# A change to a kernel

A Trainium2 kernel in raw Bass. Each change is traced through the code before it is run; then its result is given, and at the end why.

## The inputs

From the reference program:

~~~python
kernel_name = 'mk_vit_tower_d1_tok_img768_r4_92568a'
~~~

The reference program's inputs, by name, type and shape:

~~~text
x: float32 [16, 3, 64, 64]
L0_tok_W0: float32 [64, 48]
L0_tok_b0: float32 [64]
L0_tok_W1: float32 [64, 192]
L0_tok_b1: float32 [64]
L0_tok_W2: float32 [64, 768]
L0_tok_b2: float32 [64]
L0_tok_Wf: float32 [192, 192]
L0_tok_bf: float32 [192]
L0_tok_idx0: int32 [4096]
L0_tok_idx1: int32 [1024]
L0_tok_idx2: int32 [256]
L0_attn_w_inp: float32 [1, 192, 576]
L0_attn_b_inp: float32 [576]
L0_attn_w_out: float32 [1, 192, 192]
L0_attn_b_out: float32 [192]
L0_attn_omega: float32 [16, 16]
L0_ffn_v_w: float32 [192]
L0_ffn_v_b: float32 []
L0_ffn_gate_w: float32 [192, 8]
L0_ffn_gate_b: float32 [8]
L0_ffn_w1: float32 [8, 192, 768]
L0_ffn_b1: float32 [8, 768]
L0_ffn_w2: float32 [8, 768, 192]
L0_ffn_b2: float32 [8, 192]
L0_ffn_out_w: float32 [2, 192]
L0_ffn_out_b: float32 [192]
L0_ffn_bk_scale: float32 [192]
~~~

## The kernel

This version passes the check below. Parts that the changes do not touch are left out, as marked.

~~~python
from contextlib import ExitStack
import numpy as np
import concourse.bass as bass
from concourse import mybir
F32, F32R, BF16 = mybir.dt.float32, mybir.dt.float32r, mybir.dt.bfloat16
U32, I32 = mybir.dt.uint32, mybir.dt.int32
ALU = mybir.AluOpType
ACT = mybir.ActivationFunctionType
AX = mybir.AxisListType.X
P = 128
B, T, D = 16, 256, 192
NT = B * T // P
TJ = T // P
KH = D // 2
EMB = 64
H, DH, NF = 12, 16, 16
HW = NF + 1
# ... lines 18 to 20 left out
HC = H // 2
NE, FF = 8, 768
GP = 5 * (NE + 1)
TW = 2 * P
REGION = B * T + TW
NSLOT = NE * REGION + TW
XW = D + EMB
NTILE = (2 * B * T + NE * (TW - 1)) // TW
# ... lines 29 to 43 left out
def wait_apart(eng, sem, value):
    eng.wait_ge(sem, value)
    eng.nop(nofuse=True)
def tokens_block(nc, a, keep, c, h_dram, x2_dram, tbl_dram):
    with ExitStack() as ctx:
        sb = lambda n, s, d=F32: ctx.enter_context(nc.sbuf_tensor("t_" + n, s, d))
        sem = lambda n: ctx.enter_context(nc.semaphore(n))
        ident_r, ew1 = keep["ident_r"], keep
        ident, made = ident_r[:].bitcast(F32), sb("made", [P, P])
        lent = keep["w2s"][:].rearrange("p n u d -> p (n u d)").bitcast(F32)
        at = [0]
# ... lines 55 to 63 left out
        t1 = borrow(96, B, 2, 64)
# ... lines 65 to 70 left out
        w1 = sb("w1", [96, 2, EMB])
        w2 = sb("w2", [48, 16, EMB])
        bias = sb("bias", [P, 3])
        up2 = sb("up2", [P, TJ, 16])
        top = sb("top", [P, B, EMB])
        wf02 = sb("wf02", [P, D])
# ... lines 77 to 86 stand in the diff
        raw = hs.rearrange("p b j d -> p (b j d)").rearrange("p (n r f) -> p n r f", n=2, r=RING)
        raw_a, raw_b = raw[:, 0], raw[:, 1]
        bank = [ctx.enter_context(nc.psum_tensor(f"tk{i}", [P, 512], F32)) for i in range(8)]
        idx_in, params_in, up1_in, top_in = sem("idx_in"), sem("params_in"), sem("up1_in"), sem("top_in")
        got1, got2, got0 = sem("got1"), sem("got2"), [sem(f"got0_{t}") for t in range(TJ)]
        const_ready, zeros_ready = sem("ident_ready"), sem("zeros_ready")
# ... lines 93 to 105 stand in the diff
        def wait_out(eng, *which):
            for par in range(2):
                n = [number[g] for g in which if number[g] % 2 == par]
                if n:
                    eng.wait_ge(group_out[par], max(n) // 2 + 1)
        @block.sync
        def _(sp):
            sp.dma_start(idx[:], a["idx"].bitcast(U32)).then_inc(idx_in, 16)
            for dst, src in ((w2[:], a["w2"]), (w1[:], a["w1"]), (bias[:], a["tok_b"]), (up2[:], a["up2"]),
                             (wf02[0:EMB], a["wf"][0:EMB]), (wf02[EMB:P], a["wf"][2 * EMB:]),
                             (wf1[0:EMB], a["wf"][EMB:2 * EMB]), (wf1[EMB:EMB + 1], a["bf"])):
                sp.dma_start(dst, src).then_inc(params_in, 16)
            sp.dma_start(top[0:EMB], a["w0_b0"].unsqueeze(1).broadcast_to([EMB, B, EMB])).then_inc(top_in, 16)
            sp.dma_start(fine[EMB:P], a["up1"].unsqueeze(1).broadcast_to([EMB, B, T])).then_inc(up1_in, 16)
            sp.wait_ge(pads_ready, 3)
            sp.dma_start(tbl_dram.rearrange("(p n) c -> p (n c)", p=P), pads[:].rearrange("p n c -> p (n c)")).then_inc(pads_out, 16)
            sp.dma_start(x2_dram[B * T:].rearrange("(j p) c -> p j c", j=2), no_row[:].unsqueeze(1).broadcast_to([P, 2, XW])).then_inc(pads_out, 16)
            of_expert = lambda rows, e: a["ew1"][rows, 2 * e:2 * e + 2].rearrange("k u f -> k (u f)")
            for e in range(NE):
                if e == RING:
                    sp.wait_ge(omega_zero, 1)
# ... lines 127 to 133 stand in the diff
                    sp.wait_ge(w1_low, 2 * (e - RING + 1))
                sp.dma_start(raw_a[:, e % RING], of_expert(slice(0, P), e)).then_inc(raw_in[e % RING], 16)
                for r in (0, EMB):
                    sp.dma_start(raw_b[r:r + EMB, e % RING], of_expert(slice(P, D), e)).then_inc(raw_in[e % RING], 16)
            h_half = h_dram.rearrange("p b (j d) -> p b j d", j=TJ)
            for t in range(TJ):
                for q in range(B // 4):
# ... lines 141 to 143 left out
                    if t and q == 1:
                        sp.wait_ge(h_out[0], 16 * (B // 4))
                        sp.wait_ge(h_out[1], 16)
                        sp.dma_start(c["hb"][:, 0], h_half[:, 0]).then_inc(c["h_in"], 16)
            sp.wait_ge(pads_out, 32)
        @block.gpsimd
        def _(pool):
            nc.gpsimd.memset(made[:], 0.0).then_inc(const_ready, 1)
            pool.wait_ge(const_ready, 1)
            nc.gpsimd.affine_select(out=made[:], in_=made[:], compare_op=ALU.not_equal, fill=1.0, base=0,
                                    pattern=[[-1, P]], channel_multiplier=1).then_inc(const_ready, 1)
            pool.wait_ge(const_ready, 2)
            nc.gpsimd.tensor_copy(ident_r[:], made[:]).then_inc(const_ready, 1)
            nc.gpsimd.iota(pad_id[:], [[1, NSLOT // P]], base=0, channel_multiplier=NSLOT // P).then_inc(pad_id_ready, 1)
# ... lines 158 to 166 left out
            nc.gpsimd.memset(top[EMB:P], 0.0).then_inc(zeros_ready, 1)
            pool.wait_ge(zeros_ready, 1)
            nc.gpsimd.memset(o1[EMB:EMB + 1], 1.0).then_inc(zeros_ready, 1)
# ... lines 170 to 180 left out
            g.iota(c["eight"][:], [[1, NE]], base=0, channel_multiplier=0,
                   allow_small_or_imprecise_dtypes=True).then_inc(const_made, 1)
            g.iota(c["region"][:], [[REGION, NE]], base=0, channel_multiplier=0,
                   allow_small_or_imprecise_dtypes=True).then_inc(const_made, 1)
# ... lines 185 to 188 left out
            g.affine_select(out=causal[:], in_=causal[:], compare_op=ALU.is_ge, fill=0.0, base=0,
                            pattern=[[1, P]], channel_multiplier=-1).then_inc(const_shaped, 1)
            g.affine_select(out=before[:], in_=before[:], compare_op=ALU.is_gt, fill=0.0, base=0,
                            pattern=[[1, P]], channel_multiplier=-1).then_inc(const_shaped, 1)
            g.affine_select(out=block_mask[:], in_=block_mask[:], compare_op=ALU.is_ge, fill=0.0, base=0,
                            pattern=[[-NF, HC], [0, VW]], channel_multiplier=1).then_inc(const_shaped, 1)
            g.affine_select(out=own_head[:, 0:1], in_=own_head[:, 0:1], compare_op=ALU.is_gt, fill=0.0, base=half,
                            pattern=[[0, 1]], channel_multiplier=-1).then_inc(const_shaped, 1)
            g.affine_select(out=own_head[:, 1:2], in_=own_head[:, 1:2], compare_op=ALU.is_ge, fill=0.0, base=-half,
                            pattern=[[0, 1]], channel_multiplier=1).then_inc(const_shaped, 1)
            pool.wait_ge(const_shaped, 5)
            g.affine_select(out=block_mask[:], in_=block_mask[:], compare_op=ALU.is_gt, fill=0.0, base=NF,
                            pattern=[[NF, HC], [0, VW]], channel_multiplier=-1).then_inc(const_cut, 1)
            pool.wait_ge(const_cut, 1)
        @block.tensor
        def _(pe):
            pe.wait_ge(const_ready, 3)
            for n, (what, k) in enumerate(groups):
                ps = bank[n % 8]
# ... lines 208 to 220 left out
                elif what == "p2":
# ... lines 222 to 224 left out
                    for j in range(16):
                        last = pe.matmul(ps[EMB:P, 0:B * 16], w2[:, j], v[:, j % 2, j // 2], start=j == 0, stop=j == 15)
                elif what == "p1":
                    wait_out(pe, ("t1", 2), ("t1", 3))
# ... lines 229 to 239 stand in the diff
                        wait_out(pe, ("p2", 0), ("p1", 0), ("p1", 1))
                        pe.wait_ge(top_in, 16)
                        pe.wait_ge(zeros_ready, 2)
                    for m in range(2):
                        b, cut = 2 * k + m, slice(m * D, (m + 1) * D)
                        pe.matmul(ps[0:EMB, cut], top[:, b], wf02[:], start=True, stop=True)
                        last = pe.matmul(ps[EMB:P, cut], o1[:, b * 64:(b + 1) * 64], wf1[:], start=True, stop=True)
# ... lines 247 to 253 left out
                else:
                    t, n2 = k // 8, k % 8
                    if k == 0:
                        pe.wait_ge(up1_in, 16)
                    wait_out(pe, ("t0", 4 * t + n2 // 2), ("mix", n2))
                    for m in range(2):
# ... lines 260 to 267 stand in the diff
                ps = bank[n % 8]
                for e in weights_before.get((what, k), ()):
                    weights(e)
                if what == "t1" and k == par and par == 0:
                    eng.wait_ge(got1, 16 * 8)
                    copy(r1[:], g1[:].rearrange("p j b q -> p b j q")).then_inc(regrouped1, 1)
                if what == "t0" and k % 4 == (par - number[("t0", k - k % 4)]) % 2:
                    t, half = k // 4, slice(8 * par, 8 * par + 8)
                    if t == 0:
                        eng.wait_ge(params_in, 16 * 8)
                        copy(r0[:, par, :, 48:], up2[:, par].unsqueeze(1).broadcast_to([P, B, 16])).then_inc(up2_spread, 1)
                    eng.wait_ge(got0[t], 16 * 16)
                    copy(r0[:, t, half, 0:48].rearrange("p b (j e) -> p b j e", e=3),
                         g0[:, t].rearrange("p j (b e) -> p b j e", e=3)[:, half]).then_inc(regrouped0, 1)
                eng.wait_ge(group_done, n + 1)
                if what == "t2":
                    ins = copy(t2[:, 2 * k:2 * k + 2].rearrange("q b j p -> q (b j p)"), ps[0:48, :])
                elif what == "t1":
                    ins = copy(t1[:, 4 * k:4 * k + 4].rearrange("q b j p -> q (b j p)"), ps[0:96, :])
                elif what == "p2":
                    eng.wait_ge(params_in, 16 * 8)
                    eng.wait_ge(zeros_ready, 1)
                    ins = add_bias(top[EMB:P, :, 48:], ps[EMB:P, 0:B * 16].rearrange("e (b t) -> e b t", b=B), bias[EMB:P, 2:3])
                elif what == "p1":
# ... lines 292 to 298 stand in the diff
                    t, n4 = k // 4, k % 4
                    ins = copy(fine[0:EMB, 4 * n4:4 * n4 + 4, t * P:(t + 1) * P], ps[0:EMB, :].rearrange("q (b p) -> q b p", b=4))
                else:
                    t, n2 = k // 8, k % 8
                    if k < 2:
                        eng.wait_ge(w1_low, 2 * NE)
                    ins = copy(hs[:, 2 * n2:2 * n2 + 2, t], ps[:, 0:2 * D].rearrange("p (b d) -> p b d", b=2))
                ins.then_inc(group_out[par], 1)
        @block.vector
        def _(dve):
            dve.memset(omega, 0.0).then_inc(omega_zero, 1)
            dve.wait_ge(pad_id_ready, 1)
            dve.tensor_scalar(pads[:, :, 0].bitcast(I32), pad_id[:], TW - 1, B * T, ALU.bitwise_and, ALU.bitwise_or).then_inc(pads_ready, 1)
# ... lines 312 to 314 left out
            def low_parts(e):
                dve.wait_ge(w1_high, 2 * e + 1)
                dve.tensor_tensor(w1l[:, e], raw_a[:, e % RING], w1h[:, e].bitcast(F32), ALU.subtract).then_inc(w1_low, 1)
                dve.wait_ge(w1_high, 2 * e + 2)
                dve.tensor_tensor(w1s[EMB:P, e], raw_b[EMB:P, e % RING], w1s[EMB:P, e].bitcast(F32), ALU.subtract
                                  ).then_inc(w1_low, 1)
# ... lines 321 to 333 stand in the diff
                act.wait_ge(raw_in[e % RING], 48 * (e // RING + 1))
# ... lines 335 to 342 stand in the diff
    w2s = keep["w2s"]
    out_tokens = out[0:B * T].rearrange("(b j p) d -> b p j d", j=TJ, p=P)
    x2_tokens = x2_dram[0:B * T].rearrange("(b j p) d -> b p j d", j=TJ, p=P)
    NP = H // 2
    CF = HC * NF
    CV = HC * VW
    with ExitStack() as ctx:
        sb = lambda n, s, d=F32: ctx.enter_context(nc.sbuf_tensor("a_" + n, s, d))
        raw = sb("raw", [P, UT, D])
        ps = lambda n, s: ctx.enter_context(nc.psum_tensor("a_" + n, s, F32))
        sem = lambda n: ctx.enter_context(nc.semaphore(n))
        causal, before, ones, block_mask, own_head = (c[n] for n in ("causal", "before", "ones", "block_mask", "own_head"))
        eps_col, eight, region, minus_half, entry = (c[n] for n in ("eps_col", "eight", "region", "minus_half", "entry"))
        wqkv, w_out, w_gate, h_out = c["wqkv"], c["w_out"], c["w_gate"], c["h_out"]
# ... lines 357 to 364 stand in the diff
        feat = [sb(f"feat{j}", [P, 2 * H, NF]) for j in range(TJ)]
        split = [sb(f"split{j}", [P, 2 * H, 3, NF], F32R) for j in range(TJ)]
        values = sb("values", [P, 2, TJ * H + 1, VW])
        qb_t = sb("qb_t", [CF, NP, TJ, 2, P], F32R)
        kf_t = sb("kf_t", [CF, NP, T], F32R)
# ... lines 370 to 374 left out
        att = sb("att", [P, TJ, D])
# ... lines 376 to 378 left out
        xn2_t = sb("xn2_t", [KH + 1, 2, T])
        best, where = sb("best", [P, TJ, NE]), sb("where", [P, TJ, NE], U32)
        gap, prob, total = sb("gap", [P, TJ]), sb("prob", [P, TJ]), sb("total", [P, TJ])
        pick, sel = sb("pick", [P, 2, TJ, NE]), sb("sel", [P, 2, TJ, NE])
# ... lines 383 to 394 stand in the diff
        past = FA[0:1, 512:512 + NTILE * NE].rearrange("p (n e) -> p n e", e=NE)
# ... lines 396 to 402 stand in the diff
            scattered h2_stored x2_stored cleared tail rstd1_ready rstd2_ready norm_step att_step
            raw_in high low table_set count_done table_step table_ready""".split()
        s = {n: sem("b_" + n) for n in names}
# ... lines 406 to 422 left out
        def _(sp):
# ... lines 424 to 426 left out
            def emit(i, one, two, tail, choice):
# ... lines 428 to 436 left out
                if one:
                    if not (fixed(i) and i == 0):
                        wait_apart(sp, s["low"], i)
                    sp.dma_start(raw[:], a["ew2"][:, bass.ds(i, 1)].rearrange("k u f d -> k (u f) d")).then_inc(s["raw_in"], 16)
                if tail:
                    wait_apart(sp, s["h2_ready"], i - 1)
                    sp.dma_start(out_tokens[bass.ds(i - 2, 1)].rearrange("b p j d -> (b p) j d"),
                                 hb[:, (i + 2) % 4]).then_inc(s["h2_stored"], 16)
                    wait_apart(sp, s["xn2_ready"], i - 1)
                    rows = x2_tokens[bass.ds(i - 2, 1)].rearrange("b p j d -> (b p) j d")
                    sp.dma_start(rows[:, :, 0:D], xn2[:]).then_inc(s["x2_stored"], 16)
                    sp.dma_start(rows[:, :, D:XW], xn2[:, :, P:D]).then_inc(s["x2_stored"], 16)
# ... lines 449 to 452 left out
        def _(pool):
            g = nc.gpsimd
# ... lines 455 to 466 stand in the diff
                pool.wait_ge(s[ready], 2 * b + 1)
                g.tensor_tensor(out[:], var_eps[ready][:], minus_half[:], ALU.pow).then_inc(s[ready], 1)
            def low_part(i, j):
                wait_apart(pool, s["hi_ready"], 4 * i + 2 * j + 2)
                for n, c in ((0, 1), (1, 2)):
                    own = slice(n * H, (n + 1) * H)
# ... lines 473 to 482 stand in the diff
                        out=tbl_dram, in_=entry[:, k, j], in_offset=None,
                        out_offset=bass.IndirectOffsetOnAxis(ap=slot[:, k, j:j + 1], axis=0)
                    ).then_inc(s["scattered"], 16)
            def emit(i, one, two, tail, choice):
# ... lines 487 to 498 left out
                if one:
                    low_part(i, 0)
                    wait_apart(pool, s["high"], i + 1)
                    v = lambda c: w2s[:, bass.ds(i, 1), :, c * D:(c + 1) * D].rearrange("k u f d -> k (u f) d")
                    g.tensor_tensor(v(1), raw[:], v(0).bitcast(F32), ALU.subtract).then_inc(s["low"], 1)
                    if not (fixed(i) and i == B - 1):
# ... lines 505 to 510 stand in the diff
            part, seg, col = first.ap
# ... lines 512 to 518 stand in the diff
                    for j in range(TJ):
                        last = pe.transpose(dst[0:KH, c * T + j * P:c * T + (j + 1) * P],
                                            src[:, j, c * KH:(c + 1) * KH], ident[:])
                return last
            def emit(i, one, two, tail, choice):
# ... lines 524 to 542 left out
                def average(n):
                    j, g = n // NG, n % NG
                    if n == 0:
                        if not fixed(i) or i >= 2:
                            pe.wait_ge(s["att_ready"], i - 1)
                        pe.wait_ge(s["v_out"], i)
                    o = j * 2 * P + g * GH * VW
                    pe.wait_ge(s["s_out"], 6 * b + n + 1)
                    for r in range(GH):
                        h = j * H + g * GH + r
                        own_and_zeros = values[:, (i + 1) % 2, h:TJ * H + 1:TJ * H - h]
                        last = pe.matmul(beside(o + r * VW), masked[n % 2][:, r],
# ... lines 555 to 565 stand in the diff
                                         split[j][:, H + 2 * n:H + 2 * n + 2].rearrange("p h c f -> p (h c f)"),
                                         ident_r[:], start=True, stop=True)
                    last.then_inc(s["kT_done"], 1)
# ... lines 569 to 574 left out
                def turn_att():
                    pe.wait_ge(s["att_ready"], i - 1)
                    pe.wait_ge(s["kT_out"], TJ * known(i))
                    turn(R[2], att).then_inc(s["attT_done"], 1)
# ... lines 579 to 596 left out
                def turn_second():
                    pe.wait_ge(s["xn2_ready"], i - 1)
                    pe.wait_ge(s["v_out"], known(i + 1))
                    if not one:
                        pe.wait_ge(s["kT_out"], TJ * B)
                    turn(R[3], xn2).then_inc(s["xn2T_done"], 1)
# ... lines 603 to 649 left out
                    prefix()
                if one:
                    pe.wait_ge(s["xn_ready"], i + 1)
# ... lines 653 to 659 stand in the diff
                    project()
                if one:
                    pe.wait_ge(s["xnT_out"], i + 1)
                    qk(0)
                if one:
# ... lines 665 to 673 stand in the diff
                if one:
                    qk(1)
                if two:
# ... lines 677 to 688 left out
                if one:
# ... lines 690 to 692 left out
                    pe.wait_ge(s["v_out"], i + 1)
                    pe.wait_ge(s["lo_ready"], 4 * i + 2)
                    turn_keys(0)
                if one:
                    pe.wait_ge(s["shift_done"], TJ * (i + 1))
# ... lines 698 to 731 left out
        def _(act):
            def emit(i, one, two, tail, choice):
                b = i - 1
                def features(j):
                    act.wait_ge(s["shift_done"], TJ * i + j + 1)
                    act.activation(feat[j][:], feat[j][:], ACT.Exp).then_inc(s["exp_done"], 1)
                    act.wait_ge(s["exp_done"], 4 * i + 2 * j + 1)
                    act.activation(feat[j][:], feat[j][:], ACT.Identity, bias=eps_col[:, 0:1]).then_inc(s["exp_done"], 1)
# ... lines 740 to 761 left out
                def ratio(b):
                    act.wait_ge(s["gap_ready"], b + 1)
                    act.activation(prob[:], gap[:], ACT.Exp).then_inc(s["prob_ready"], 1)
                if tail:
                    act.wait_ge(s["attT_done"], i - 1)
                    act.copy(att_t[0:KH].rearrange("d c t -> d (c t)"), R[2][0:KH]).then_inc(s["attT_out"], 1)
                if fixed(i) and i == B + 1:
# ... lines 769 to 775 stand in the diff
                    act.copy(values[:, i % 2, 0:TJ * H, 0:DH], R[3][:, 0:TJ * D].rearrange("p (h d) -> p h d", d=DH)
                             ).then_inc(s["v_out"], 1)
                    features(0)
                if tail:
                    act.wait_ge(s["xn2T_done"], i - 1)
                    act.copy(xn2_t[0:KH].rearrange("d c t -> d (c t)"), R[3][0:KH]).then_inc(s["xn2T_out"], 1)
# ... lines 782 to 788 left out
                if one:
# ... lines 790 to 793 left out
                    act.copy(qf_t[:], FA[0:CF, NP * P:(NP + 2) * P].rearrange("p (c t) -> p c t", c=2)).then_inc(s["qf_out"], 1)
            sched(act, emit)
        @block.vector
        def _(dve):
            v = nc.vector
            v.memset(count[:], 0.0).then_inc(s["cleared"], 1)
            def norm_stats(src, stats, mv, sem_name, b):
                for j in range(TJ):
                    v.bn_stats(stats[:, j], src[:, j]).then_inc(s[sem_name], 1)
                wait_apart(dve, s[sem_name], 5 * b + 2)
                for j in range(TJ):
                    v.bn_aggr(mv[:, j], stats[:, j]).then_inc(s[sem_name], 1)
            def norm_apply(src, mv, rstd, dst, sem_name, done, rstd_ready, b):
                dve.wait_ge(s[rstd_ready], 2 * (b + 1))
                for j in range(TJ):
                    v.tensor_scalar(dst[:, j], src[:, j], mv[:, j, 0:1], rstd[:, j:j + 1], ALU.subtract, ALU.mult
                                    ).then_inc(s[done if j else sem_name], 1)
            def bc(ap, n):
                return ap.unsqueeze(2).broadcast_to([P, ap.shape[1], n])
            def stats1(b):
                wait_apart(dve, s["h_in"], 16 * (b + 1))
                norm_stats(hb[:, b % 4], stats, mv, "norm_step", b)
            def apply1(b):
# ... lines 817 to 823 stand in the diff
                dve.wait_ge(s["qk_done"], TJ * i + j + 1)
                v.tensor_reduce(top[:], sc[:, :, 0:NF], AX, ALU.max).then_inc(s["top_done"], 1)
                dve.wait_ge(s["top_done"], n + 1)
                v.tensor_reduce(top_k[:], top[:, H:], AX, ALU.max).then_inc(s["top_done"], 1)
                v.tensor_tensor(shift[:, 0:H], sc[:, 0:H, NF], top[:, 0:H], ALU.add).then_inc(s["top_done"], 1)
                dve.wait_ge(s["top_done"], n + 3)
                v.tensor_scalar(shift[:, H:], sc[:, H:, NF], top_k[:, 0:1], None, ALU.add).then_inc(s["top_done"], 1)
                dve.wait_ge(s["top_done"], n + 4)
                if not (fixed(i) and i == 0):
# ... lines 833 to 838 stand in the diff
                    dve.wait_ge(s["av_done"], 6 * (i - 1) + n - 1)
                v.tensor_tensor(masked[n % 2], S[n % 2][:], causal[:].unsqueeze(1).broadcast_to([P, GH, P]), ALU.mult
                                ).then_inc(s["s_out"], 1)
            def emit(i, one, two, tail, choice):
                more = one and not (fixed(i) and i == B - 1)
# ... lines 844 to 867 left out
                    take_state(i - 1)
                if two:
# ... lines 870 to 875 stand in the diff
                    feature_scores(i, 0)
                if two:
# ... lines 878 to 880 left out
                if one:
# ... lines 882 to 898 left out
            def take_state(b):
                dve.wait_ge(s["state_done"], b + 1)
                if not fixed(b) or b >= 1:
                    dve.wait_ge(s["av_done"], 6 * (b - 1) + 2)
                v.tensor_tensor(state[:], M[0:CF, 0:2 * CV].rearrange("p (c x) -> p c x", c=2),
                                block_mask[:].rearrange("p h v -> p (h v)").unsqueeze(1).broadcast_to([CF, 2, CV]),
                                ALU.mult).then_inc(s["state_out"], 1)
            def normalise(b):
# ... lines 907 to 910 left out
                v.tensor_scalar(by_j, ab[:, :, :, DH], EPS_F * NF, None, ALU.add).then_inc(s["att_step"], 1)
# ... lines 912 to 1002 left out
def experts_block(nc, a, keep, x2_dram, tbl_dram, out, v_dram, run_dram):
    ident_r, pot, ex_i, row_i = keep["ident_r"], keep["pot"], keep["ex_i"], keep["row_i"]
    ident = ident_r[:].bitcast(F32)
# ... lines 1006 to 1013 left out
    KP = KT // 2
    HOLD = (20, 27)
    with ExitStack() as ctx:
        sb = lambda n, s, d=F32: ctx.enter_context(nc.sbuf_tensor("e_" + n, s, d))
        ps = lambda n, s: ctx.enter_context(nc.psum_tensor("e_" + n, s, F32))
        sem = lambda n: ctx.enter_context(nc.semaphore(n))
# ... lines 1020 to 1027 left out
        at = [0]
# ... lines 1029 to 1035 left out
        xh, xl = sb("xh", [P, 2, TW], F32R), sb("xl", [P, TW], F32R)
# ... lines 1037 to 1053 left out
        raw_b2, scale, spec_bias = y[:, 1, 0], y[:, 1, 1], y[:, 2, 0]
# ... lines 1055 to 1076 left out
        def _(sp):
            for i in range(NTILE):
# ... lines 1079 to 1103 left out
                at = sp.value_load(row_i[0:1, i:i + 1], min_val=0, max_val=NE * REGION)
# ... lines 1105 to 1108 left out
        def _(pool):
# ... lines 1110 to 1122 left out
            def add_spectrum(n):
                pool.wait_ge(s["spec_ready"], n + 1)
                for k in range(0, KP, KP // 2):
                    at = n * KP + k
# ... lines 1127 to 1149 left out
        def _(pe):
            pe.transpose(Y[0:NT, 0, 0:P], pot[:].rearrange("p b j -> p (b j)"), ident[:]).then_inc(s["pot_done"], 1)
            pe.wait_ge(s["pot_ready"], 1)
            def turn(i, at, nth):
                pe.wait_ge(x_in[at], 32 * (nth + 1))
                if not (isinstance(i, int) and i == 0):
                    pe.wait_ge(s["x_low"], 2 * i)
                for c in range(2):
                    for j in range(2):
                        last = pe.transpose(XT[:, c, j * P:(j + 1) * P], x[:, at, j, c * P:(c + 1) * P], ident[:])
                last.then_inc(s["x_turned"], 1)
            def first(i, par):
# ... lines 1162 to 1212 left out
        def _(act):
# ... lines 1214 to 1217 left out
            def high(i):
# ... lines 1219 to 1222 left out
            def emit(i, front, back_):
                if front:
# ... lines 1225 to 1227 left out
                    for f in range(FT):
                        act.wait_ge(s["hid_done"], FT * i + f + 1)
                        act.activation(hid[:, f], HID[:, f % 4, f // 4], ACT.Gelu_apprx_tanh,
                                       bias=b1[:, bass.ds(e, 1), f]).then_inc(s["hid_ready"], 1)
# ... lines 1232 to 1249 left out
        def _(dve):
            g = nc.vector
            def low_x(i):
                dve.wait_ge(s["x_high"], i + 1)
                if i:
                    dve.wait_ge(s["hid_done"], FT * i)
                g.tensor_tensor(xl[:], XT[:, 0], xh[:, 0].bitcast(F32), ALU.subtract).then_inc(s["x_low"], 1)
                g.tensor_tensor(xl1[:], XT[:, 1], xh[:, 1].bitcast(F32), ALU.subtract).then_inc(s["x_low"], 1)
# ... lines 1258 to 1340 left out
            def spec_rows(n, first, last):
# ... lines 1342 to 1344 left out
                base = n_chain[0]
                n_chain[0] += last - first
                for k in range(first, last):
                    dve.wait_ge(s["chain_step"], base + k - first + 1)
                    ins = g.scalar_tensor_tensor(out=spec[:, k], in0=w_spec[:, 1], scalar=green[:, 1, n * KP + k:n * KP + k + 1],
# ... lines 1350 to 1397 left out
            g.tensor_tensor(raw_b2, raw_b2, spec_bias, ALU.add).then_inc(s["b2_step"], 1)
# ... lines 1399 to 1401 left out
            g.tensor_tensor(b2[32:32 + NE], raw_b2[32:32 + NE], b2[32:32 + NE].bitcast(F32), ALU.subtract).then_inc(s["b2_low"], 1)
            for i in range(NTILE + 1):
                if i < NTILE:
                    for f in range(0, FT, 2):
                        dve.wait_ge(s["hid_high"], 3 * i + f // 2 + 1)
                        g.tensor_tensor(hl[:, f:f + 2].rearrange("p f t -> p (f t)"), hid[:, f:f + 2].rearrange("p f t -> p (f t)"),
                                        hh[:, f:f + 2].rearrange("p f t -> p (f t)").bitcast(F32), ALU.subtract).then_inc(s["hid_low"], 1)
                        if f == 0 and i + 1 < NTILE:
                            low_x(i + 1)
                if i > 0:
                    for j in range(2):
                        dve.wait_ge(s["low_ready"], 2 * (i - 1) + j + 1)
                        own = y[:, (i - 1) % YR, j]
                        g.scalar_tensor_tensor(out=own, in0=Y[:, j, 0:D], scalar=tag[:, (i - 1) % TR, j, 1:2], in1=own,
                                               op0=ALU.mult, op1=ALU.add).then_inc(s["y_ready"], 1)
# ... lines 1417 to 1421 left out
def vit_layer(nc, a, out):
# ... lines 1423 to 1426 left out
    with ExitStack() as ctx:
        sb = lambda n, s: ctx.enter_context(nc.sbuf_tensor(n, s, F32))
        ident_r = ctx.enter_context(nc.sbuf_tensor("ident", [P, P], F32R))
# ... lines 1430 to 1433 left out
        ex_i, row_i = (ctx.enter_context(nc.sbuf_tensor(n, [1, NTILE], I32)) for n in ("ex_i", "row_i"))
        keep = dict(ident_r=ident_r, count=count, pot=pot, w2s=w2s, ex_i=ex_i, row_i=row_i, **w1)
        with ExitStack() as inner:
            sb = lambda n, s, d=F32: inner.enter_context(nc.sbuf_tensor("c_" + n, s, d))
            c = dict(causal=sb("causal", [P, P], BF16), before=sb("before", [P, P], BF16), ones=sb("ones", [P, P], BF16),
# ... lines 1439 to 1445 stand in the diff
            tokens_block(nc, a, keep, c, h_dram, x2_dram, tbl_dram)
            attention_block(nc, a, keep, c, h_dram, out, x2_dram, tbl_dram)
        experts_block(nc, a, keep, x2_dram, tbl_dram, out, v_dram, run_dram)
def layouts(i):
    c = np.ascontiguousarray
# ... lines 1451 to 1458 left out
    o["w0_b0"] = c(np.concatenate([i["L0_tok_W0"], np.repeat(i["L0_tok_b0"][:, None], 16, 1)], 1))
    o["w1"] = c(i["L0_tok_W1"].T.reshape(2, KH, EMB).transpose(1, 0, 2))
    o["w2"] = c(i["L0_tok_W2"].T.reshape(16, 48, EMB).transpose(1, 0, 2))
    o["tok_b"] = c(np.tile(np.stack([i[f"L0_tok_b{n}"] for n in range(3)], 1), (2, 1)))
    o["wf"] = c(i["L0_tok_Wf"].T)
    o["bf"] = i["L0_tok_bf"].reshape(1, D)
# ... lines 1465 to 1475 stand in the diff
    o["omega_t"] = c(i["L0_attn_omega"].T)
    o["ew1"] = i["L0_ffn_w1"].transpose(1, 0, 2).reshape(D, UNITS, UF)
    o["ew2"] = i["L0_ffn_w2"].reshape(NE, FF // P, P, D).transpose(2, 0, 1, 3).reshape(P, UNITS, UT, D)
    o["eb1_t"], o["eb2"] = i["L0_ffn_b1"].reshape(NE, FF // P, P).transpose(2, 0, 1), i["L0_ffn_b2"]
    o["out_wb"] = np.concatenate([i["L0_ffn_out_w"], i["L0_ffn_out_b"][None]])
    o["bk_scale"] = i["L0_ffn_bk_scale"].reshape(1, D)
    return {n: c(v) for n, v in o.items()}
# ... lines 1483 to 1489 stand in the diff
    out = nc.dram_tensor("result", (B * T + TW, D), F32, kind="ExternalOutput").ap()
    vit_layer(nc, a, out)
    r = run_bass_kernel_spmd(nc, [{"in_" + n: v for n, v in arrays.items()}], core_ids=[0])
    return r.results[0]["result"][0:B * T].reshape(B, T, D)
~~~

## The check

Each version is built for the chip and then run in the instruction-level simulator with its race detector on. The run must end, and the outputs must be finite and agree with the reference within bounds. A version can fail by a data race, a semaphore race, a deadlock, NaN or inf, wrong values, a read of memory that it has not written, or a refusal by the build. The simulator fills memory that was never written with NaN and refuses most reads of bytes that still belong to an earlier tile.

## Change 1, to the kernel above

~~~diff
--- before.py
+++ after.py
@@ -77,10 +77,13 @@
         wf1 = sb("wf1", [EMB + 1, D])
         o1 = sb("o1", [EMB + 1, B * 64])
         mix = sb("mix", [P, B, D])
-        early = mix[:].rearrange("p b d -> p (b d)")[0:KH]
-        wqk_t = early[:, 0:4 * (D + 1)].rearrange("p (n d) -> p n d", n=4)
-        omega = early[:, 4 * (D + 1):4 * (D + 1) + HC * HW].rearrange("p (h f) -> p h f", h=HC)
-        omega_sum = early[:, 4 * (D + 1) + HC * HW:4 * (D + 1) + HC * HW + HC]
+        QW = 2 * P + EMB
+        early = mix[:].rearrange("p b d -> p (b d)")
+        wqk_t = early[0:KH, 0:4 * QW].rearrange("p (n d) -> p n d", n=4)
+        omega = early[0:KH, 4 * QW:4 * QW + HC * HW].rearrange("p (h f) -> p h f", h=HC)
+        omega_sum = early[0:KH, 4 * QW + HC * HW:4 * QW + HC * HW + HC]
+        raw_v = early[:, 2048:2048 + 3 * D].rearrange("p (n d) -> p n d", n=3)
+        wqkv, QK = c["wqkv"], 2 * H * HW
         pad_id, pads, no_row = sb("pad_id", [P, NSLOT // P], I32), sb("pads", [P, NSLOT // P, 2]), sb("no_row", [P, XW])
         w1h, w1l, w1s = (ew1[n][:].rearrange("p (e u) f -> p e (u f)", e=NE) for n in ("w1h", "w1l", "w1s"))
         RING = 4
@@ -93,13 +96,14 @@
         regrouped0, regrouped1, up2_spread = sem("regrouped0"), sem("regrouped1"), sem("up2_spread")
         group_done, group_out = sem("group_done"), [sem("group_out_v"), sem("group_out_a")]
         att_in, omega_zero, omega_ready = sem("att_in"), sem("omega_zero"), sem("omega_ready")
+        split_step = sem("split_step")
         const_made, const_shaped, const_cut, eps_ready = sem("const_made"), sem("const_shaped"), sem("const_cut"), sem("eps_ready")
         h_out = c["h_out"]
         raw_in, w1_high, w1_low = [sem(f"raw_in{n}") for n in range(RING)], sem("w1_high"), sem("w1_low")
         pad_id_ready, pads_ready, pads_out = sem("pad_id_ready"), sem("pads_ready"), sem("pads_out")
         block = ctx.enter_context(nc.Block())
         groups = [("t2", k) for k in range(8)] + [("t1", k) for k in range(4)] + \
-            [("p2", 0), ("p1", 0), ("p1", 1), ("fold", 0), ("fold", 1)] + [("mix", k) for k in range(8)]
+            [("fold", 0), ("p1", 0), ("fold", 1), ("p1", 1), ("fold", 2), ("p2", 0)] + [("mix", k) for k in range(8)]
         for t in range(TJ):
             groups += [("t0", 4 * t + k) for k in range(4)] + [("h", 8 * t + k) for k in range(8)]
         number = {g: n for n, g in enumerate(groups)}
@@ -127,7 +131,8 @@
                     for h in range(HC):
                         sp.dma_start(omega[h * NF:(h + 1) * NF, h, 0:NF], a["omega_t"]).then_inc(att_in, 16)
                     sp.dma_start(wqk_t, a["wqk_t"]).then_inc(att_in, 16)
-                    for dst, src in ((c["wqkv"][:, :, 2 * H * HW:], a["wv"]), (c["w_out"][:], a["w_out"]), (c["w_gate"][:], a["w_gate"])):
+                    sp.dma_start(raw_v, a["wv"]).then_inc(att_in, 16)
+                    for dst, src in ((c["w_out"][:], a["w_out"]), (c["w_gate"][:], a["w_gate"])):
                         for rows in (slice(0, KH), slice(KH, KH + 1)):
                             sp.dma_start(dst[rows], src[rows]).then_inc(att_in, 16)
                 if e >= RING:
@@ -229,11 +234,11 @@
                     for j in range(2):
                         last = pe.matmul(ps[0:EMB, :], w1[:, j], t1[:, 8 * k:8 * k + 8, j], start=j == 0, stop=j == 1)
                 elif what == "fold":
-                    rows = KH + k
-                    pe.wait_ge(att_in, 16 * (HC + 7))
+                    pe.wait_ge(att_in, 16 * (HC + 6))
                     pe.wait_ge(omega_ready, 1)
                     for m in range(4):
-                        last = pe.matmul(ps[0:rows, m * HC * HW:(m + 1) * HC * HW], wqk_t[:, m, k * KH:k * KH + rows],
+                        first = (0, P, P + EMB)[k]
+                        last = pe.matmul(ps[:, m * HC * HW:(m + 1) * HC * HW], wqk_t[:, m, first:first + P],
                                          omega.rearrange("d h f -> d (h f)"), start=True, stop=True)
                 elif what == "mix":
                     if k == 0:
@@ -260,8 +265,8 @@
                         b = 2 * n2 + m
                         last = pe.matmul(ps[:, m * D:(m + 1) * D], fine[:, b, t * P:(t + 1) * P], mix[:, b], start=True, stop=True)
                 last.then_inc(group_done, 1)
-        weights_before = {("t1", 0): (0,), ("t1", 1): (0,), ("p2", 0): range(1, NE), ("p1", 0): range(1, NE)}
-        def copy_out(eng, par, copy, add_bias, scale, weights):
+        weights_before = {("t1", 0): (0,), ("t1", 1): (0,), ("fold", 0): range(1, NE), ("p1", 0): range(1, NE)}
+        def copy_out(eng, par, copy, add_bias, split_weights, weights):
             for n, (what, k) in enumerate(groups):
                 if n % 2 != par:
                     continue
@@ -292,7 +297,7 @@
                     eng.wait_ge(params_in, 16 * 8)
                     ins = add_bias(o1[0:EMB, k * 512:(k + 1) * 512], ps[0:EMB, :], bias[0:EMB, 1:2])
                 elif what == "fold":
-                    ins = scale(c["wqkv"][0:KH + k, k, 0:2 * H * HW], ps[0:KH + k, 0:2 * H * HW], float(DH) ** -0.25)
+                    ins = split_weights(k, ps)
                 elif what == "mix":
                     ins = copy(mix[:, 2 * k:2 * k + 2].rearrange("p b d -> p (b d)"), ps[:, 0:2 * D])
                 elif what == "t0":
@@ -321,13 +326,27 @@
             def low_and_omega(e):
                 low_parts(e)
                 if e == NE - 1:
-                    dve.wait_ge(att_in, 16 * (HC + 7))
+                    dve.wait_ge(att_in, 16 * (HC + 6))
                     dve.tensor_reduce(omega_sum, omega[:, :, 0:NF], AX, ALU.add).then_inc(omega_zero, 1)
                     dve.wait_ge(omega_zero, 2)
                     dve.tensor_scalar(omega[:, :, NF], omega_sum, 0.5, None, ALU.mult).then_inc(omega_ready, 1)
+            def split_weights(k, ps):
+                high = (0, 2, 3)[k]
+                rows = (slice(0, P), slice(EMB, P), slice(96, 97))[k]
+                low = 1 if k == 0 else high
+                folded = float(DH) ** -0.25
+                dve.tensor_scalar(wqkv[:, high, 0:QK], ps[:, 0:QK], folded, None, ALU.mult).then_inc(split_step, 1)
+                dve.tensor_copy(wqkv[:, high, QK:], raw_v[:, k]).then_inc(split_step, 1)
+                dve.wait_ge(split_step, 3 * k + 1)
+                ins = dve.scalar_tensor_tensor(out=wqkv[rows, low, 0:QK], in0=ps[rows, 0:QK], scalar=folded,
+                                               in1=wqkv[rows, high, 0:QK].bitcast(F32), op0=ALU.mult, op1=ALU.subtract)
+                dve.wait_ge(split_step, 3 * k + 2)
+                dve.tensor_tensor(wqkv[rows, low, QK:], raw_v[rows, k], wqkv[rows, high, QK:].bitcast(F32), ALU.subtract
+                                  ).then_inc(split_step, 1)
+                return ins
             copy_out(dve, 0, lambda o, i: dve.tensor_copy(o, i),
-                     lambda o, i, s: dve.tensor_scalar(o, i, s, None, ALU.add),
-                     lambda o, i, f: dve.tensor_scalar(o, i, f, None, ALU.mult), low_and_omega)
+                     lambda o, i, s: dve.tensor_scalar(o, i, s, None, ALU.add), split_weights, low_and_omega)
+            dve.wait_ge(split_step, 9)
         @block.scalar
         def _(act):
             def high_parts(e):
@@ -335,8 +354,7 @@
                 act.copy(w1h[:, e], raw_a[:, e % RING]).then_inc(w1_high, 1)
                 act.copy(w1s[:, e], raw_b[:, e % RING]).then_inc(w1_high, 1)
             copy_out(act, 1, lambda o, i: act.copy(o, i),
-                     lambda o, i, s: act.activation(o, i, ACT.Identity, bias=s),
-                     lambda o, i, f: act.mul(o, i, f), high_parts)
+                     lambda o, i, s: act.activation(o, i, ACT.Identity, bias=s), None, high_parts)
 def attention_block(nc, a, keep, c, h_dram, out, x2_dram, tbl_dram):
     ident_r, count, pot = keep["ident_r"], keep["count"], keep["pot"]
     ident = ident_r[:].bitcast(F32)
@@ -357,8 +375,8 @@
         hb = c["hb"]
         stats, mv, rstd1 = sb("stats", [P, TJ, 6]), sb("mv", [P, TJ, 2]), sb("rstd1", [P, TJ])
         var_eps = {n: sb("var_eps_" + n, [P, TJ]) for n in ("rstd1_ready", "rstd2_ready")}
-        xn = sb("xn", [P, TJ, D])
-        xn_t = sb("xn_t", [KH + 1, 2, T])
+        xn = sb("xn", [P, TJ, XW])
+        xh, xl = sb("xh", [P, 2, T], F32R), sb("xl", [P, 2, T], F32R)
         top = sb("top", [P, 2 * H])
         top_k = sb("top_k", [P, 1])
         shift = sb("shift", [P, 2 * H])
@@ -383,12 +401,12 @@
         chosen = sb("chosen", [P, TJ, NE], BF16)
         slot_e = sb("slot_e", [P, TJ, NE])
         ex_i, row_i = keep["ex_i"], keep["row_i"]
-        sheet = sb("sheet", [1, 448])
+        sheet = feat[0][0:1].rearrange("p h f -> p (h f)")
         PAD = NE // 2
-        table = [sheet[:, 32 * n:32 * n + NE] for n in range(4)]
+        table = [sheet[:, NE * n:NE * (n + 1)] for n in range(4)]
         n_of, tiles_i, tiles_f, jump = table[0], table[1].bitcast(I32), table[2], table[3]
-        sums = [sheet[:, 128 + 32 * n:128 + 32 * n + PAD + NE] for n in range(4)]
-        tile_no, ex_f, row_f = (sheet[:, 256 + 64 * n:256 + 64 * n + NTILE] for n in range(3))
+        sums = [sheet[:, 32 + 12 * n:32 + 12 * n + PAD + NE] for n in range(4)]
+        tile_no, ex_f, row_f = (sheet[:, 80 + 40 * n:80 + 40 * n + NTILE] for n in range(3))
         slot, slot_f = sb("slot", [P, 2, TJ], U32), sb("slot_f", [P, 2, TJ])
         FA, FB = ps("fa", [P, 1024]), ps("fb", [P, 1024])
         R = [FA[:, 0:512], FA[:, 512:1024], FB[:, 0:512], FB[:, 512:1024]]
@@ -396,7 +414,7 @@
         S = [ps(f"s{i}", [P, GH, P]) for i in range(2)]
         AB = ps("ab", [P, 512])
         M = ps("misc", [P, 512])
-        names = """setup xn_ready xnT_done xnT_out qk_done v_done v_out top_done shift_done
+        names = """setup xl_ready xn_ready xnT_done xnT_out qk_done v_done v_out top_done shift_done
             feat_raw exp_done hi_ready lo_ready qT_done kT_done qf_done qT_out kT_out qf_out state_done state_out
             s_done s_out av_done att_ready attT_done attT_out proj_done h2_ready xn2_ready xn2T_done xn2T_out logit_done
             logit_out found gap_ready prob_ready picked chosen_ready counted slots_ready prefix_done place_step rows_ready
@@ -455,12 +473,16 @@
             g.memset(values[:, :, 0:TJ * H, DH:VW], 1.0).then_inc(s["setup"], 1)
             g.memset(values[:, :, TJ * H:], 0.0).then_inc(s["setup"], 1)
             pool.wait_ge(s["setup"], 2)
-            g.memset(xn_t[KH:KH + 1], 1.0).then_inc(s["setup"], 1)
+            constant = att[:].rearrange("p j d -> p (j d)")[EMB:P, 0:T]
+            g.memset(constant, 0.0).then_inc(s["setup"], 1)
             pool.wait_ge(s["setup"], 3)
+            for row in (0, 32):
+                g.memset(constant[row:row + 1], 1.0).then_inc(s["setup"], 1)
+            pool.wait_ge(s["setup"], 5)
+            g.tensor_copy(xl[EMB:P, 1], constant).then_inc(s["setup"], 1)
             g.memset(att_t[KH:KH + 1], 1.0).then_inc(s["setup"], 1)
-            pool.wait_ge(s["setup"], 4)
             g.memset(xn2_t[KH:KH + 1], 1.0).then_inc(s["setup"], 1)
-            pool.wait_ge(s["setup"], 5)
+            pool.wait_ge(s["setup"], 8)
             def rstd(ready, b, mv, out, sem_name, count):
                 wait_apart(pool, s[sem_name], count)
                 g.tensor_scalar(var_eps[ready][:], mv[:, :, 1], EPS_LN, None, ALU.add).then_inc(s[ready], 1)
@@ -473,10 +495,6 @@
                     g.tensor_tensor(split[j][:, own, c], feat[j][:, own], split[j][:, own, 0].bitcast(F32), ALU.subtract
                                     ).then_inc(s["lo_ready"], 1)
             rstd("rstd1_ready", 0, mv, rstd1, "norm_step", 4)
-            for n in range(3):
-                g.memset(sums[n], 0.0).then_inc(s["table_set"], 1)
-            g.iota(tile_no, [[1, NTILE]], base=0, channel_multiplier=0,
-                   allow_small_or_imprecise_dtypes=True).then_inc(s["table_set"], 1)
             def store_slots(j):
                 for k in range(2):
                     pool.indirect_dma_start(
@@ -505,6 +523,11 @@
                         rstd("rstd1_ready", i + 1, mv, rstd1, "norm_step", 5 * (i + 1) + 4)
                     low_part(i, 1)
             sched(pool, emit)
+            pool.wait_ge(s["state_done"], B)
+            for n in range(3):
+                g.memset(sums[n], 0.0).then_inc(s["table_set"], 1)
+            g.iota(tile_no, [[1, NTILE]], base=0, channel_multiplier=0,
+                   allow_small_or_imprecise_dtypes=True).then_inc(s["table_set"], 1)
             pool.wait_ge(s["scattered"], 16 * 4 * B)
         def beside(o):
             first = AB[:, o:o + 2 * VW].rearrange("p (n v) -> p n v", v=VW)
@@ -512,7 +535,7 @@
             return bass.AP(tensor=first.tensor, offset=first.offset, ap=[part, (SPARE - o, 2), seg, col])
         @block.tensor
         def _(pe):
-            pe.wait_ge(s["setup"], 5)
+            pe.wait_ge(s["setup"], 8)
             pe.wait_ge(s["cleared"], 1)
             def turn(dst, src, n=KH):
                 for c in range(2):
@@ -555,11 +578,15 @@
                                          own_and_zeros.unsqueeze(1).broadcast_to([P, 2, 2, VW]),
                                          start=n == 0 and r == 0, stop=True, skip_group_check=True)
                     last.then_inc(s["av_done"], 1)
+                def products(to, j, columns):
+                    rows = slice(j * P, (j + 1) * P)
+                    for n, (x, w) in enumerate(((xh[:, 0], 0), (xh[:, 0], 1), (xh[:, 1], 2), (xl[:, 0], 0), (xl[:, 1], 3))):
+                        if n == 3:
+                            pe.wait_ge(s["xl_ready"], 2 * (i + 1))
+                        last = pe.matmul(to, x[:, rows], wqkv[:, w, columns], start=n == 0, stop=n == 4)
+                    return last
                 def qk(j):
-                    for c in range(2):
-                        last = pe.matmul(R[1 - j][:, 0:2 * H * HW], xn_t[0:KH + c, c, j * P:(j + 1) * P],
-                                         wqkv[0:KH + c, c, 0:2 * H * HW], start=c == 0, stop=c == 1)
-                    last.then_inc(s["qk_done"], 1)
+                    products(R[1 - j][:, 0:2 * H * HW], j, slice(0, 2 * H * HW)).then_inc(s["qk_done"], 1)
                 def turn_keys(j):
                     for n in range(NP):
                         last = pe.matmul(FB[0:CF, n * P:(n + 1) * P],
@@ -653,7 +680,10 @@
                     if not (fixed(i) and i == 0):
                         pe.wait_ge(s["qT_out"], TJ * i)
                         pe.wait_ge(s["qf_out"], i)
-                    turn(R[0], xn).then_inc(s["xnT_done"], 1)
+                    for c in range(2):
+                        for j in range(TJ):
+                            last = pe.transpose(R[0][:, c * T + j * P:c * T + (j + 1) * P], xn[:, j, c * P:(c + 1) * P], ident[:])
+                    last.then_inc(s["xnT_done"], 1)
                 if two:
                     score(2)
                 if tail:
@@ -665,9 +695,7 @@
                     if not (fixed(i) and i == 0):
                         pe.wait_ge(s["kT_out"], TJ * i)
                     for j in range(TJ):
-                        for c in range(2):
-                            last = pe.matmul(R[3][:, j * D:(j + 1) * D], xn_t[0:KH + c, c, j * P:(j + 1) * P],
-                                             wqkv[0:KH + c, c, 2 * H * HW:], start=c == 0, stop=c == 1)
+                        last = products(R[3][:, j * D:(j + 1) * D], j, slice(2 * H * HW, 2 * H * HW + D))
                     last.then_inc(s["v_done"], 1)
                 if two:
                     average_before()
@@ -769,7 +797,7 @@
                     ratio(i - 3)
                 if one:
                     act.wait_ge(s["xnT_done"], i + 1)
-                    act.copy(xn_t[0:KH].rearrange("d c t -> d (c t)"), R[0][0:KH]).then_inc(s["xnT_out"], 1)
+                    act.copy(xh[:].rearrange("d c t -> d (c t)"), R[0]).then_inc(s["xnT_out"], 1)
                     act.wait_ge(s["raw_in"], 16 * (i + 1))
                     act.copy(w2s[:, bass.ds(i, 1), :, 0:D].rearrange("k u f d -> k (u f) d"), raw[:]).then_inc(s["high"], 1)
                     act.wait_ge(s["v_done"], i + 1)
@@ -817,7 +845,13 @@
                 if not (fixed(b) and b == 0):
                     dve.wait_ge(s["xnT_done"], b)
                 dve.wait_ge(s["norm_step"], 5 * b + 4)
-                norm_apply(hb[:, b % 4], mv, rstd1, xn, "norm_step", "xn_ready", "rstd1_ready", b)
+                dve.wait_ge(s["rstd1_ready"], 2 * (b + 1))
+                for j in range(TJ):
+                    for at, columns in ((D, slice(P, D)), (0, slice(0, D))):
+                        h1 = hb[:, b % 4, j, columns]
+                        last = v.tensor_scalar(xn[:, j, at:at + h1.shape[1]], h1, mv[:, j, 0:1], rstd1[:, j:j + 1],
+                                               ALU.subtract, ALU.mult)
+                    last.then_inc(s["xn_ready" if j else "norm_step"], 1)
             def feature_scores(i, j):
                 sc = R[1 - j][:, 0:2 * H * HW].rearrange("p (h f) -> p h f", f=HW)
                 n = 8 * i + 4 * j
@@ -833,6 +867,11 @@
                     dve.wait_ge(s["lo_ready"], 4 * (i - 1) + 2 * j + 2)
                     dve.wait_ge(s["qf_done" if j else "state_done"], i)
                 v.tensor_tensor(feat[j][:], sc[:, :, 0:NF], bc(shift[:], NF), ALU.subtract).then_inc(s["shift_done"], 1)
+            def low_x(i):
+                dve.wait_ge(s["xnT_out"], i + 1)
+                v.tensor_tensor(xl[:, 0], R[0][:, 0:T], xh[:, 0].bitcast(F32), ALU.subtract).then_inc(s["xl_ready"], 1)
+                v.tensor_tensor(xl[0:EMB, 1], R[0][0:EMB, T:2 * T], xh[0:EMB, 1].bitcast(F32), ALU.subtract
+                                ).then_inc(s["xl_ready"], 1)
             def mask(i, n):
                 dve.wait_ge(s["s_done"], 6 * (i - 1) + n + 1)
                 if not (fixed(i) and i == 1) or n >= 2:
@@ -870,6 +909,8 @@
                     mask(i, 1)
                 if choice:
                     place(i - 3)
+                if one:
+                    low_x(i)
                 if tail:
                     project(i - 2)
                 if one:
@@ -1439,7 +1480,7 @@
                      block_mask=sb("block_mask", [HC * NF, HC, VW], BF16), own_head=sb("own_head", [HC * NF, 2]),
                      eps_col=sb("eps_col", [P, 1]), eight=sb("eight", [P, NE]), region=sb("region", [P, NE]),
                      minus_half=sb("minus_half", [P, TJ]), entry=sb("entry", [P, 2, TJ, 2]),
-                     wqkv=sb("wqkv", [KH + 1, 2, 2 * H * HW + D]), w_out=sb("w_out", [KH + 1, 2, D]),
+                     wqkv=sb("wqkv", [P, 4, 2 * H * HW + D], F32R), w_out=sb("w_out", [KH + 1, 2, D]),
                      w_gate=sb("w_gate", [KH + 1, 2, NE + 1]), hb=sb("hb", [P, 4, TJ, D]),
                      h_in=inner.enter_context(nc.semaphore("h_in")),
                      h_out=[inner.enter_context(nc.semaphore(f"h_out{n}")) for n in range(1 + B // 4)])
@@ -1465,11 +1506,14 @@
     o["up1"] = upsampling(64)
     o["up2"] = c(upsampling(16).T.reshape(TJ, P, 16).transpose(1, 0, 2))
     w, b = i["L0_attn_w_inp"][0], i["L0_attn_b_inp"]
-    o["wqk_t"] = c(np.concatenate([w.T, b[:, None]], 1)[:2 * D].reshape(4, KH, D + 1).transpose(1, 0, 2))
+    wb = np.concatenate([w, b[None]])
+    gap = np.zeros((31, 3 * D), np.float32)
+    twice = np.concatenate([wb[:D], wb[P:D], wb[D:], gap, wb[D:], gap])
+    o["wqk_t"] = c(twice[:, :2 * D].T.reshape(4, KH, 2 * P + EMB).transpose(1, 0, 2))
+    o["wv"] = c(np.stack([twice[n:n + P, 2 * D:] for n in (0, P, P + EMB)], 1))
     def halves(w, b):
         n = w.shape[1]
         return np.concatenate([w.reshape(2, KH, n).transpose(1, 0, 2), np.broadcast_to(b, (1, 2, n))], 0)
-    o["wv"] = halves(w[:, 2 * D:], b[2 * D:])
     o["w_out"] = halves(i["L0_attn_w_out"][0], i["L0_attn_b_out"])
     o["w_gate"] = halves(np.concatenate([i["L0_ffn_gate_w"], i["L0_ffn_v_w"][:, None]], 1),
                          np.append(i["L0_ffn_gate_b"], i["L0_ffn_v_b"]))
@@ -1483,7 +1527,7 @@
 def kernel(**inputs):
     import concourse.bacc as bacc
     from concourse.bass_utils import run_bass_kernel_spmd
-    nc = bacc.Bacc("TRN2", target_bir_lowering=False, num_devices=1, dynamic_dma_scratch_size=8192)
+    nc = bacc.Bacc("TRN2", target_bir_lowering=False, num_devices=1, dynamic_dma_scratch_size=4096)
     arrays = layouts({n: np.asarray(v) for n, v in inputs.items()})
     a = {n: nc.dram_tensor("in_" + n, v.shape, mybir.dt.from_np(v.dtype), kind="ExternalInput").ap()
          for n, v in arrays.items()}
~~~

### Trace

1. The hunks, in order.
- `early` now spans all 128 partitions of `mix`; new `QW`, `raw_v` (columns 2048..2623), `QK`.
- New semaphore `split_step`; `groups` reordered with three folds.
- `a["wv"]` now lands in `raw_v`.
- Folds wait `HC + 6` and write full 128-row products.
- `weights_before` keys `fold 0`; `scale` becomes `split_weights`, with a final `split_step` wait of 9.
- `xn` widens to 256; `xh`, `xl` replace `xn_t`; `sheet` aliases `feat[0]`; `xl_ready` is added.
- Setup counts go from 5 to 8; `sums` and `tile_no` are set after `sched`.
- `products`, the `xn` transposes, `apply1` and `low_x` are new or changed.
- `wqkv` is [128, 4, 600] F32R; host layouts change; DMA scratch goes from 8192 to 4096.

2. Sizes. D=192, KH=96, HC=6, HW=17, so QK=408. `mix` has 16*192=3072 columns. `wqk_t` ends at 4*320=1280, `omega` at 1382, `omega_sum` at 1388. `raw_v` covers 2048..2623: slice 0 is 2048..2239, slice 1 is 2240..2431, slice 2 is 2432..2623. All fit, with no mutual overlap.

3. Host rows. `twice` is 192+64+1+31+1+31=320 rows. Starts 0, 128, 192 give: k=0 features 0..127; k=1 features 128..191 twice; k=2 features 128..191, bias at partition 64, zeros, bias at 96, zeros. Slot 2 becomes high in rows 0..63 and low in rows 64..127. Slot 3 is high, with the low bias at row 96. Slot 1 is the low part of the first 128. In `products`, xh0·w0 + xh0·w1 + xh1·w2 + xl0·w0 + xl1·w3 gives high-high, high-low and low-high for both chunks, plus both bias parts. This needs `xn` columns 192..255 to repeat 128..191, which `for at, columns in ((D, slice(P, D)), ...)` writes. It also needs ones in xl rows 64 and 96, written through `constant[row:row+1]`. The arithmetic is right.

4. `att_in`: 6 omega DMAs + `wqk_t` + `raw_v` + 4 = HC+6 = 12. The count agrees in PE and DVE.

5. Group numbers: t2 0..7, t1 8..11, fold0 12, p1-0 13, fold1 14, p1-1 15, fold2 16, p2 17, mix 18..25. All folds are even, hence on Vector, so passing `None` to Scalar is never called. p1 and p2 are odd, hence on Scalar. `wait_out(pe, ("p2", 0), ("p1", 0), ("p1", 1))` has only odd numbers: it waits `group_out[1]` at 17//2+1=9 and nothing on `group_out[0]`.

6. Does fold0 at n=12 deadlock? PE waits `omega_ready`, which needs Vector's `low_parts(7)`, which needs Scalar's `high_parts(1..7)`. Scalar runs those before waiting for group 13, through `("p1", 0): range(1, NE)`. No cycle.

7. `split_weights`: `tensor_scalar` and `tensor_copy` raise `split_step` to 3k+2. The `scalar_tensor_tensor` waits 3k+1, the `tensor_tensor` 3k+2. The `ins` returned is the last reader of PSUM, so bank reuse on `group_out[0]` is sound. Each operation has at most one PSUM tensor, and its operands start in equal quadrants. However, the closing `tensor_tensor(..., raw_v[rows, k], ...)` comes after `ins`, and its only signal is `split_step`, on which only Vector waits.

8. Who overwrites `raw_v`? `mix[:, 2*k:2*k+2]` covers 384k..384k+383. mix 5 covers 1920..2303 (n=23, odd, Scalar); mix 6 covers 2304..2687 (n=24, Vector itself). mix 5 overlaps all of slice 0 and columns 2240..2303 of slice 1. Slice 0's last read raises `split_step` to 3; fold1's `ins` waits for 4, so it follows that read. The slice 1 read is fold1's trailing `tensor_tensor` on partitions 64..127, issued after the `ins` that raises `group_out[0]` to 8.

9. What does Scalar know at mix 5? It waits `group_done` 24. PE before that has waited, at mix 0, only for the odd side. Bank reuse calls for n-8: n=22 needs group 14, count 14//2+1=8, and n=23 needs group 15 on the odd side. The line making that wait is left out. A reuse wait by n-8 brings in fold1's `ins`, not the `tensor_tensor` behind it. Fold2's `ins` (count 9), whose `split_step` wait of 7 would cover it, is first needed at n=24. The mix, p1, fold and copy-out lines printed bring no further Vector increment to Scalar, and `dve.wait_ge(split_step, 9)` is at the end of Vector's stream. So the read of partitions 64..127, columns 2240..2303, and Scalar's write of them appear unordered. In time the read will normally finish first, but nothing waits for it. The Trainium skill says engines synchronise only through semaphores.

10. PE's own reads of `wqk_t` and `omega` are covered: matmuls complete in order and `group_done` follows them. `omega_sum` is ordered through `omega_ready`.

11. Setup counts: 2 + 1 + 2 + 1 + 1 + 1 = 8. PE waits 8, so xl rows 64..127 are written before use. `low_x` writes only rows 0..63 of chunk 1.

12. Is `xl` overwritten while PE reads it? Before `low_x(i)` Vector has passed `qk_done` 2i in `feature_scores(i-1, 1)`, and qk(1) follows the v products. For R[0]: qk(1) overwrites it, but qk(0) already waited `xl_ready` 2(i+1). qk(0) writes R[1], another bank. Scalar reads R[0] before `xnT_out`, Vector after. Scalar's next write to `xh` follows a transpose that PE issues after `xl_ready` 2i. These close.

13. PE at qk(0) waits for `low_x(i)`, which needs `xnT_out`, which needs the transposes issued earlier. In the printed lines Vector needs nothing later from PE before `low_x`. No cycle is seen. `norm_step` stays at 5 per batch.

14. `sheet`: NTILE=(8192+2040)//256=39, last column 160+39=199 of 384; the pieces do not overlap. Pool's `hi_ready` waits and `state_done` 16 precede the memsets. The table code is left out, so its position against `table_set` cannot be tested.

15. Space in the attention block: +4800 +512 +2048 -1792 -4096 = +1472 bytes, total not formable. Whether 4096 bytes of scratch suffice for the indirect scatters the Trainium skill does not say.

16. Weighing: values, counts and the attention handshakes hold. The one fault is fold1's trailing read of `raw_v[:, 1]` against Scalar's mix 5 copy. It depends on an unseen bank wait being no stronger than n-8. The forecast is a data race found by the detector, with a pass possible if a stronger wait stands in the omitted lines.

Verdict before the run: it fails with a data race (chance of passing: 40 in 100).

### Result

The version failed with a data race.

~~~text
RaceCondition: Single-core race (core 0)
WRITE(t_mix) without proper synchronization with prior op READ(t_mix) which is DVE instruction #38, but this WRITE is only synchronized with DVE instructions through #37.
Prior Instruction I-635 : DVE TensorTensor wait:S[split_step]>=5 out=[dt.float32r@c_wqkv_set+155208:[[2400, 64], [1, 192]]] in=[dt.float32@t_mix_set+198848:[[3072, 64], [1, 192]], dt.float32@c_wqkv_set+155208:[[2400, 64], [1, 192]]] op=AluOpType.subtract  update:S[split_step]++1
Current Instruction I-736 : ACT TensorCopy wait:S[group_done]>=24 out=[dt.float32@t_mix_set+1920:[[3072, 128], [1, 384]]] in=[dt.float32@tk7_set:[[512, 128], [1, 384]]]  update:S[group_out_a]++1
~~~

## Trying a fix

Step 9 found it: I-635, DVE #38, is fold 1's trailing `tensor_tensor` on `raw_v`. I-736 is Scalar's mix 5 copy, ordered only through #37, the returned `ins`. The subtraction must precede the instruction that raises `group_out[0]`; swapping them needs no new wait on Scalar.

~~~diff
--- before.py
+++ after.py
@@ -338,11 +338,9 @@
                 dve.tensor_scalar(wqkv[:, high, 0:QK], ps[:, 0:QK], folded, None, ALU.mult).then_inc(split_step, 1)
                 dve.tensor_copy(wqkv[:, high, QK:], raw_v[:, k]).then_inc(split_step, 1)
-                dve.wait_ge(split_step, 3 * k + 1)
-                ins = dve.scalar_tensor_tensor(out=wqkv[rows, low, 0:QK], in0=ps[rows, 0:QK], scalar=folded,
-                                               in1=wqkv[rows, high, 0:QK].bitcast(F32), op0=ALU.mult, op1=ALU.subtract)
                 dve.wait_ge(split_step, 3 * k + 2)
                 dve.tensor_tensor(wqkv[rows, low, QK:], raw_v[rows, k], wqkv[rows, high, QK:].bitcast(F32), ALU.subtract
                                   ).then_inc(split_step, 1)
-                return ins
+                return dve.scalar_tensor_tensor(out=wqkv[rows, low, 0:QK], in0=ps[rows, 0:QK], scalar=folded,
+                                                in1=wqkv[rows, high, 0:QK].bitcast(F32), op0=ALU.mult, op1=ALU.subtract)
             copy_out(dve, 0, lambda o, i: dve.tensor_copy(o, i),
                      lambda o, i, s: dve.tensor_scalar(o, i, s, None, ALU.add), split_weights, low_and_omega)
~~~

Fold 1's `raw_v` read becomes #37 and the instruction raising `group_out[0]` becomes #38, so the order Scalar already has covers the read. The wait for `3 * k + 2` covers both high parts, and the total stays 9. The last weight write is no longer under `split_step`, but `group_out[0]` signals it to Tensor. The remaining risk is a hidden fault in the attention block, likely around the aliased `sheet`, whose table code is left out. Chance of passing: 77 in 100.

The patched version failed with a data race.

~~~text
RaceCondition: Serialization hazard (Pool instruction with Q7 core 2 writing SBUF partitions 96-111 then Pool instruction with Q7 core 0 writing SBUF partitions 96-111): the earlier instruction is Pool instruction #74 and engine Pool is only synchronized with Pool instructions through #73 when the current instruction issues; two Q7 cores both reading, or both writing, the same 16 SBUF partitions at the same time can corrupt data and hang the Pool engine (seen on trn2 hardware). Make the Pool engine wait for the earlier instruction's completion before it issues the current one.
Earlier instruction:
I-928 :  PL TensorCopy wait:S[b_setup]>=5 out=[dt.float32r@a_xl_set+33024:[[512, 64], [1, 256]]] in=[dt.float32@a_att_set+24576:[[384, 64], [1, 256]]]  update:S[b_setup]++1
Current instruction:
[cut]
~~~

### A second try, on top of the first

The first fault is gone; another that it hid now shows. The earlier instruction, I-928 (Pool #74), is `g.tensor_copy(xl[EMB:P, 1], constant)`: it starts at partition 64, so core 2 writes 96-111. The current instruction is cut from the message, but the next line printed is the memset of `att_t[KH:KH + 1]`; it starts at partition 96, which gives core 0 those same partitions. Pool is synchronized only through #73, since its wait for `setup` 5 precedes the copy. The change replaced the separate `setup` waits here by one at 8. The copy raises `setup` from 5 to 6, so Pool has to wait for 6 before the memset. One wait also covers the `xn2_t` memset. Both memsets use core 0 from partition 96, as the two `constant` row memsets use core 0, so none of these pairs needs another.

~~~diff
--- before.py
+++ after.py
@@ -479,4 +479,5 @@
             pool.wait_ge(s["setup"], 5)
             g.tensor_copy(xl[EMB:P, 1], constant).then_inc(s["setup"], 1)
+            pool.wait_ge(s["setup"], 6)
             g.memset(att_t[KH:KH + 1], 1.0).then_inc(s["setup"], 1)
             g.memset(xn2_t[KH:KH + 1], 1.0).then_inc(s["setup"], 1)
~~~

The six increments up to and including the copy precede the new wait, so it can be met, and core 2 has finished with partitions 96-111 before core 0 writes them. The total of 8 and Tensor's wait for it stay as they were, and no space is added. The run stopped in the attention setup, so the new products, `low_x` and the aliased `sheet` remain unproved; a hidden race there is the main risk. Chance of passing: 77 in 100.

The patched version passed the check.

The first try removed the race on `t_mix`, and the second removed the Pool hazard. The last pass confirms both in the simulator; the patched version was not run on a chip. The patch cures both faults and keeps the whole change. It gives up the freedom of Pool's last two setup memsets to start while the copy into `xl` is still running, and in each fold the increment of `group_out[0]` now comes after the subtraction on `raw_v` as well. That `group_out[0]` brings the last weight write to Tensor, as the first try says, also follows from the printed `wait_out(pe, ("t0", 4 * t + n2 // 2), ("mix", n2))`, which waits for counts above fold 2's 9. The added wait was run only together with the swap.

## Why change 1 failed

A write needs an ordering that covers every earlier read of its bytes, as the first message says. Scalar can learn of Vector's work only through increments that reach it, and an increment on a compute instruction covers that instruction and the compute instructions in front of it in Vector's queue, which the Trainium skill calls strict FIFO. Before the change `a["wv"]` went straight into `c["wqkv"]`, so `mix` held no such data.

The second rule comes from the second message. Two Q7 cores must not both write, or both read, the same 16 partitions at once, so Pool has to wait for the first instruction before it issues one in which another core does so on the same partitions. Before the change no copy from partition 64 stood ahead of the `att_t` memset. The memset of `xn_t` stood there, also starting at partition 96, and it was waited for.

On a chip both are real. The skill says that engines synchronise only through semaphores; whether the late read would ever lose to so much intervening work was not run. The second message reports its hazard as seen on trn2 hardware.

The trace in hindsight. The verdict was right, but step 16 was too narrow in naming one fault. Step 9 decided the first one, with the layout in step 2 and the columns in step 8. The first result also settles the doubt in step 16 about a stronger hidden bank wait.

Step 11 added up the setup counts and the wait on PE, and both hold. It did not compare which Q7 cores write the same partitions in consecutive Pool instructions, so it missed the second fault, which the first one hid.

One slip: step 14's "last column 160+39=199". `row_f` spans 160..198, and 199 is the exclusive end. It still fits in 384.

Step 9 rested on the left-out bank wait and step 14 on left-out table code; both said so. The pass of the patched version supports the verdicts on values and handshakes, in the simulator only.

To carry over. When a change parks data that compute instructions read in a buffer that another engine later overwrites, check that the compute instruction carrying the cross-engine increment is the last read of that data or is issued after it, not merely after the last read of PSUM. Between Pool instructions that start at different partitions, check also whether two Q7 cores meet on the same 16 partitions without a wait.
